# A change to a kernel

A Trainium2 kernel in raw Bass. Each change is traced through the code before it is run; then its result is given, and at the end why.

## The inputs

From the reference program:

~~~python
kernel_name = 'mk_perceiver_d1_seqx_r4_1ae3d5'
~~~

The reference program's inputs, by name, type and shape:

~~~text
x: float32 [2, 64, 256]
ctx_1024: float32 [2, 1024, 256]
L0_xattn_Wq: float32 [256, 1024]
L0_xattn_Wkv: float32 [256, 2048]
L0_xattn_null_key: float32 [64]
L0_xattn_null_value: float32 [64]
L0_xattn_Wout: float32 [1024, 256]
L0_xattn_bout: float32 [256]
L0_attn_Wq: float32 [256, 256]
L0_attn_Wk: float32 [256, 256]
L0_attn_Wv: float32 [256, 512]
L0_attn_Wg: float32 [256, 512]
L0_attn_Wgk1: float32 [256, 16]
L0_attn_Wgk2: float32 [16, 256]
L0_attn_bgk2: float32 [256]
L0_attn_Wo: float32 [512, 256]
L0_attn_g_norm_weight: float32 [128]
L0_ffn_wg: float32 [256, 8]
L0_ffn_fc1_w: float32 [8, 1024, 256]
L0_ffn_fc1_b: float32 [8, 1024]
L0_ffn_fc2_w: float32 [8, 1024, 256]
L0_ffn_fc2_b: float32 [8, 256]
L0_ffn_ln_gamma: float32 [256]
L0_ffn_ln_beta: float32 [256]
~~~

## The kernel

This version passes the check below. Parts that the changes do not touch are left out, as marked.

~~~python
from contextlib import ExitStack
import numpy as np
import concourse.bass as bass
from concourse import mybir
F32 = mybir.dt.float32
F32R = mybir.dt.float32r
BF16 = mybir.dt.bfloat16
U32 = mybir.dt.uint32
ALU = mybir.AluOpType
ACT = mybir.ActivationFunctionType
AX = mybir.AxisListType
P = 128
B, S, D = 2, 64, 256
NK = 1024
H, DH = 16, 64
INNER = H * DH
DC = D // P
CK = 256
NC = NK // CK
KT = CK // P
G = 2
HG = H // G
PG = HG // 2
NPAIR = H // 2
PK = PG // KT
LH, LDK, LDV, LR = 4, 64, 128, 16
LEVELS = [32, 16, 8, 4, 2, 1]
NL = len(LEVELS)
GATE_NORM = 16.0
E, FH = 8, 1024
FC = FH // P
N_TOK = B * S
CAP = 2 * int(1.25 * ((N_TOK + E - 1) // E))
SLOTS = 64
LN_EPS = 1e-5
GATE_EPS = 1.1920929e-07
assert B * S == P and CAP <= SLOTS
C_EYE, C_ONES, C_STRICT, C_IOTA8, C_FIRST, C_MASK, C_DECAY, C_SLOT = 0, 128, 256, 384, 392, 400, 784, 1552
C_WIDTH = C_SLOT + E * SLOTS
# ... lines 40 to 47 left out
    for n, half in enumerate(LEVELS):
        block, right = t // (2 * half), t // half % 2 == 1
        edge = block * 2 * half + half
        cols = t[right]
# ... lines 52 to 59 left out
def block_kernel(nc, a, out):
    with ExitStack() as whole:
        def sem(name):
            return whole.enter_context(nc.semaphore(name))
        def alloc(stack, name, shape, dt=F32):
            return stack.enter_context(nc.sbuf_tensor(name, shape, dt))
        ps = whole.enter_context(nc.psum_tensor("ps", [P, 8, 512], F32))
        def keep(name, shape, dt=F32):
            return alloc(whole, name, shape, dt)
        const = keep("const", [P, C_WIDTH])
# ... lines 70 to 99 left out
        attn_a = ExitStack()
        w_k_stage = alloc(attn_a, "w_k_stage", [P, G, DC, INNER // G])
        stage_t = alloc(attn_a, "stage_t", [P, 2, DC, CK])
        stage_n = alloc(attn_a, "stage_n", [P, 2, KT, D])
        w_k_h = alloc(attn_a, "w_k_h", [P, G, DC, INNER // G], F32R)
        w_k_l = alloc(attn_a, "w_k_l", [P, G, DC, INNER // G], F32R)
        ctxT_h = alloc(attn_a, "ctxT_h", [P, 2, DC, CK], F32R)
        ctxT_l = alloc(attn_a, "ctxT_l", [P, 2, DC, CK], F32R)
        keys = alloc(attn_a, "keys", [P, 2, PG, CK])
        ctx_h = alloc(attn_a, "ctx_h", [P, 2, KT, D], F32R)
        ctx_l = alloc(attn_a, "ctx_l", [P, 2, KT, D], F32R)
        NE = 4
        ex = alloc(attn_a, "ex", [P, NE, 512])
        ex_h = alloc(attn_a, "ex_h", [P, NE, 512], F32R)
        ex_l = alloc(attn_a, "ex_l", [P, NE, 512], F32R)
        q_blk = alloc(attn_a, "q_blk", [P, NPAIR, B, P])
        null_k = alloc(attn_a, "null_k", [P, P])
        null_kt = alloc(attn_a, "null_kt", [P, P])
        qT = alloc(attn_a, "qT", [P, NPAIR, P])
        alloc(attn_a, "rest_of_seven_experts", [P, 4864])
        attn_b = ExitStack()
        w_v = alloc(attn_b, "w_v", [P, DC, INNER])
        w_out = alloc(attn_b, "w_out", [P, FC, D])
        mixT = alloc(attn_b, "mixT", [P, DC, H, B, S])
        ex_sum = alloc(attn_b, "ex_sum", [P, H, B, S])
        w_q = mixT[:, 0].rearrange("p h b s -> p (h b s)").rearrange("p (c n) -> p c n", c=DC)
# ... lines 126 to 184 left out
        ld_ctxT = [sem(f"ld_ctxT{n}") for n in range(B * NC)]
# ... lines 186 to 194 left out
        var_ready = sem("var_ready")
        rstd_ready = sem("rstd_ready")
        xn_ready = sem("xn_ready")
        xnT_psum = sem("xnT_psum")
        xnT_ready = sem("xnT_ready")
        zero_ready = sem("zero_ready")
        q_blk_zero = sem("q_blk_zero")
        q_psum = sem("q_psum")
        q_tanh = sem("q_tanh")
        q_ready = sem("q_ready")
        nk_tanh = sem("nk_tanh")
        null_psum = sem("null_psum")
        null_ready = sem("null_ready")
        wk_high = sem("wk_high")
        wk_ready = sem("wk_ready")
        ctxT_high = sem("ctxT_high")
        ctxT_ready = sem("ctxT_ready")
        ctx_ready = sem("ctx_ready")
        k_psum = sem("k_psum")
        k_ready = sem("k_ready")
        s_psum = sem("s_psum")
        e_ready = sem("e_ready")
        el_ready = sem("el_ready")
        esum_ready = sem("esum_ready")
        mix_done = sem("mix_done")
        mixT_ready = sem("mixT_ready")
# ... lines 221 to 281 left out
        NU = len(units)
        STEPS = NU * KT
        AHEAD = KT + 1
        def mix_bank(half, g):
            return 2 * half + g
        K_BANK, S_BANK = 4, 6
        NULL_BANK = (3, 0)
        Y_BANK = (2, 5)
        def den_bank(g):
            return (4, 6)[g]
        def value_bank(g):
            return (5, 7)[g]
        def w_k_piece(w, i):
            return w[:, i // KT, :, (i % KT) * PK * P:(i % KT + 1) * PK * P]
        block = whole.enter_context(nc.Block())
        @block.sync
        def _(sp):
            def load_ctxT(n):
                if n >= 2:
                    sp.wait_ge(ctxT_ready, n - 1)
                cols = slice(n * CK, (n + 1) * CK)
                sp.dma_start(stage_t[:, n % 2], a["ctxT"][:, cols].rearrange("(c p) n -> p c n", p=P)).then_inc(ld_ctxT[n], 16)
            def load_ctx(n):
                if n >= 2:
                    sp.wait_ge(ctx_ready, n - 1)
                rows = slice(n * CK, (n + 1) * CK)
                sp.dma_start(stage_n[:, n % 2], a["ctx"][rows].rearrange("(t p) d -> p t d", p=P)).then_inc(ld_ctx[n], 16)
            def load_wk(i):
                sp.dma_start(w_k_piece(w_k_stage, i),
                             a["Wkv"][:, i * PK * P:(i + 1) * PK * P].rearrange("(c p) n -> p c n", p=P)).then_inc(ld_wk[i], 16)
            def chunked(name, p=P):
                return a[name].rearrange("(c p) n -> p c n", p=p)
            def in_each_row(name):
                return a[name].rearrange("(o d) -> o d", o=1).broadcast_to([P, a[name].shape[0]])
# ... lines 316 to 319 left out
            for half in range(2):
                cols = slice(half * 512, (half + 1) * 512)
                sp.dma_start(w_q[:, :, cols], chunked("Wq")[:, :, cols]).then_inc(ld_wq[half], 16)
            load_wk(1)
            sp.dma_start(null_k[:], a["null_k"]).then_inc(ld_null, 16)
# ... lines 325 to 330 left out
            sp.dma_start(const[:, C_STRICT:], a["const"][:, C_STRICT:]).then_inc(ld_const, 16)
            sp.dma_start(bout[:], in_each_row("bout")).then_inc(ld_small, 16)
            sp.dma_start(gamma[:], in_each_row("gamma")).then_inc(ld_small, 16)
            sp.dma_start(beta[:], in_each_row("beta")).then_inc(ld_small, 16)
            sp.dma_start(gnorm[:], in_each_row("gnorm")).then_inc(ld_small, 16)
            sp.dma_start(b1[:], a["b1"]).then_inc(ld_small, 16)
            for e in range(E):
                half = SLOTS * (e % 2)
                sp.dma_start(b2[half:half + SLOTS, e // 2, :],
                             a["b2"][e:e + 1, :].broadcast_to([SLOTS, D])).then_inc(ld_small, 16)
            sp.dma_start(w_v[:], a["Wkv"][:, INNER:2 * INNER].rearrange("(c p) n -> p c n", p=P)).then_inc(ld_wv, 16)
            sp.dma_start(w_out[:], chunked("Wout")).then_inc(ld_wv, 16)
            load_ctxT(2)
# ... lines 344 to 352 left out
            for n in range(3, B * NC):
                load_ctxT(n)
                load_ctx(n)
            for e in range(E):
                if e == 0:
                    sp.wait_ge(ctx_ready, B * NC)
                if e == 1:
                    sp.wait_ge(k_psum, STEPS)
                if e == 2:
                    sp.wait_ge(mix_done, STEPS)
                    sp.wait_ge(esum_ready, STEPS)
                if e == 7:
                    sp.wait_ge(wo_psum, 1)
# ... lines 366 to 369 left out
            sp.wait_ge(st_out, 16)
        @block.gpsimd
        def _(pool):
            nc.gpsimd.memset(warmer[:], 0.5).then_inc(warmer_ready, 1)
            nc.gpsimd.memset(minus_half[:], -0.5).then_inc(half_ready, 1)
            pool.wait_ge(half_ready, 1)
            for n in range(3):
                pool.wait_ge(var_ready, n + 1)
                nc.gpsimd.tensor_tensor(stat[:, n, 9:10], stat[:, n, 8:9], minus_half[:, 0:1], ALU.pow).then_inc(rstd_ready, 1)
                if n == 0:
                    nc.gpsimd.memset(ex_sum[:], 0.0).then_inc(zero_ready, 1)
                    pool.wait_ge(zero_ready, 1)
                    pool.wait_ge(null_ready, 2)
                    for r in range(2):
                        row = slice(64 * r, 64 * r + 1)
                        heads = ex_sum[row].rearrange("p (j r) b q -> p r j (b q)", r=2)[:, r]
                        nc.gpsimd.tensor_copy(heads, null_ex[row]).then_inc(null_sums, 1)
                    pool.wait_ge(null_sums, 2)
                    pool.wait_ge(ld_null_v, 16)
                    nc.gpsimd.tensor_scalar(null_ex[:], null_ex[:], null_v[:], None, ALU.mult).then_inc(null_values, 1)
                    pool.wait_ge(ld_const, 16)
                    nc.gpsimd.tensor_copy(strict_b[:], strict).then_inc(triangle_ready, 1)
                    nc.gpsimd.tensor_copy(ones_b[:], ones).then_inc(triangle_ready, 1)
                    pool.wait_ge(wo_psum, 1)
                    nc.gpsimd.memset(lowT[:], 1.0).then_inc(zero_ready, 1)
                    nc.gpsimd.memset(lqT[:], 0.0).then_inc(zero_ready, 1)
                if n == 1:
                    pool.wait_ge(qk_ready, 3)
                    for pair, first, last in ((1, 0, 4), (0, 4, NL), (1, 4, NL)):
                        pool.wait_ge(dec_ready, 2 if first == 0 else 3)
                        nc.gpsimd.tensor_tensor(kx[:, pair, first:last], decay[:, pair, first:last],
                                                lkT[:, pair].unsqueeze(1).broadcast_to([P, last - first, P]),
                                                ALU.mult).then_inc(kx_pool, 1)
                    pool.wait_ge(ms_ready, 1)
                    nc.gpsimd.tensor_tensor(lstat[:, 2], lstat[:, 1], minus_half[:], ALU.pow).then_inc(lr_ready, 1)
                if n == 2:
                    nc.gpsimd.memset(hT[:], 0.0).then_inc(zero_ready, 1)
            pool.wait_ge(var_ready, 4)
            nc.gpsimd.tensor_tensor(stat[:, 3, 9:10], stat[:, 3, 8:9], minus_half[:, 0:1], ALU.pow).then_inc(rstd_ready, 1)
        @block.scalar
        def _(act):
            seq = [0]
            def link(ins):
                seq[0] += 1
                ins.then_inc(act_seq, 1)
                act.wait_ge(act_seq, seq[0])
            def copy(dst, src, done):
                nc.scalar.activation(dst, src, ACT.Copy).then_inc(done, 1)
            def split_wk(i):
                act.wait_ge(ld_wk[i], 16)
                copy(w_k_piece(w_k_h, i), w_k_piece(w_k_stage, i), wk_high)
            def keys_tanh(kp):
                u, i = divmod(kp, KT)
                act.wait_ge(k_psum, kp + 1)
                if u >= 2:
                    act.wait_ge(s_psum, KT * (u - 1))
                src = ps[:, K_BANK + kp % 2].rearrange("p (j n) -> p j n", j=PK)
                nc.scalar.activation(keys[:, u % 2, PK * i:PK * (i + 1)], src, ACT.Tanh).then_inc(k_ready, 1)
            split_wk(0)
            act.wait_ge(ld_ctxT[0], 16)
            copy(ctxT_h[:, 0], stage_t[:, 0], ctxT_high)
            split_wk(1)
            act.wait_ge(ld_null, 16)
            nc.scalar.activation(null_kt[:], null_k[:], ACT.Tanh).then_inc(nk_tanh, 1)
            keys_tanh(0)
            for j in range(2):
                act.wait_ge(q_psum, j + 1)
                src = ps[:, 1 + j].rearrange("p (j t) -> p j t", t=P)
                nc.scalar.activation(qT[:, 4 * j:4 * j + 4], src, ACT.Tanh).then_inc(q_tanh, 1)
                split_wk(2 + j)
            keys_tanh(1)
            keys_tanh(2)
            for j in range(2):
                act.wait_ge(null_psum, j + 1)
                nc.scalar.activation(null_ex[:, 4 * j:4 * j + 4], ps[:, NULL_BANK[j]].rearrange("p (j t) -> p j t", t=P),
                                     ACT.Exp, scale=DH ** -0.5).then_inc(null_ready, 1)
            for s in range(STEPS):
                act.wait_ge(s_psum, s + 1)
                r = s % NE
                if s >= NE:
                    act.wait_ge(esum_ready, s - NE + 1)
                    act.wait_ge(mix_done, s - NE + 1)
                nc.scalar.activation(ex[:, r], ps[:, S_BANK + s % 2], ACT.Exp, scale=DH ** -0.5)
                nc.scalar.activation(ex_h[:, r], ps[:, S_BANK + s % 2], ACT.Exp, scale=DH ** -0.5).then_inc(e_ready, 1)
                if s + AHEAD < STEPS:
                    keys_tanh(s + AHEAD)
            act.preload_act_table_set("natural_log_exp_and_others")
            for g in range(G):
                act.wait_ge(mix_done, STEPS - (G - 1 - g) * KT)
                for half in range(DC):
                    copy(mixT[:, half, HG * g:HG * (g + 1), B - 1, :],
# ... lines 461 to 467 left out
            for pair in range(2):
                act.wait_ge(dec_psum, pair + 1)
                nc.scalar.activation(decay[:, pair, 0:4], ps[:, 6 + pair].rearrange("p (l t) -> p l t", t=P), ACT.Exp,
                                     scale=1.0 / GATE_NORM).then_inc(dec_ready, 1)
            act.wait_ge(dec_psum, 3)
            nc.scalar.activation(decay[:, :, 4:NL], ps[:, 2].rearrange("p (j l t) -> p j l t", j=2, t=P), ACT.Exp,
                                 scale=1.0 / GATE_NORM).then_inc(dec_ready, 1)
            act.preload_act_table_set("exp_and_others")
            act.wait_ge(v_psum, 1)
            copy(lv[:], ps[:, 4], v_ready)
            act.wait_ge(g_psum, 1)
            nc.scalar.activation(silu[:, 0], ps[:, 5], ACT.Tanh, scale=0.5).then_inc(gtanh_ready, 1)
            for h in range(LH):
                act.wait_ge(lo_psum, h // 2 + 1)
# ... lines 482 to 489 left out
            act.wait_ge(below_ready, 1)
            nc.scalar.activation(top_exp[:], below[:], ACT.Exp, accum_out=gate_sum[:, 0:1]).then_inc(top_exp_ready, 1)
            act.wait_ge(xd_psum, 1)
            copy(xd[:, :, 0:P], ps[:, 6, 0:DC * P].rearrange("p (c n) -> p c n", c=DC), xd_ready)
            for n in range(E // 2):
# ... lines 495 to 502 left out
                for half in range(2):
# ... lines 504 to 506 left out
                    nc.scalar.activation(ht[:, 4 * half:4 * half + 4], hu[:, 4 * half:4 * half + 4], ACT.Tanh,
                                         scale=0.5).then_inc(ht_ready, 1)
                if n == 0:
                    act.wait_ge(gatedT_psum, 1)
                    copy(gatedT[:], ps[:, 3].rearrange("p (n t) -> p n t", t=P), gatedT_ready)
        @block.vector
        def _(dve):
            V = nc.vector
            seq = [0]
            def link(ins):
                seq[0] += 1
                ins.then_inc(dve_seq, 1)
                dve.wait_ge(dve_seq, seq[0])
            def norm_stats(n, src):
                link(V.bn_stats(stat[:, n, 0:6], src))
                link(V.bn_aggr(stat[:, n, 6:8], stat[:, n, 0:6]))
                V.tensor_scalar(stat[:, n, 8:9], stat[:, n, 7:8], LN_EPS, None, ALU.add).then_inc(var_ready, 1)
            def normalise(n, dst, src):
                dve.wait_ge(rstd_ready, n + 1)
                return V.tensor_scalar(dst, src, stat[:, n, 6:7], stat[:, n, 9:10], ALU.subtract, ALU.mult)
            def low_part(dst, full, high):
                return V.tensor_tensor(dst, full, high.bitcast(F32), ALU.subtract)
            def split_wk(i):
                dve.wait_ge(wk_high, i + 1)
                low_part(w_k_piece(w_k_l, i), w_k_piece(w_k_stage, i), w_k_piece(w_k_h, i)).then_inc(wk_ready, 1)
            def split_ctxT(n):
                r = n % 2
                if n == 0:
                    dve.wait_ge(ctxT_high, 1)
                else:
                    dve.wait_ge(ld_ctxT[n], 16)
                    if n >= 2:
                        dve.wait_ge(k_psum, G * KT * (n - 1))
                    link(V.tensor_copy(ctxT_h[:, r], stage_t[:, r]))
                low_part(ctxT_l[:, r], stage_t[:, r], ctxT_h[:, r]).then_inc(ctxT_ready, 1)
            def split_ctx(n):
                r = n % 2
                dve.wait_ge(ld_ctx[n], 16)
                if n >= 2:
                    dve.wait_ge(mix_done, G * KT * (n - 1))
                link(V.tensor_copy(ctx_h[:, r], stage_n[:, r]))
                low_part(ctx_l[:, r], stage_n[:, r], ctx_h[:, r]).then_inc(ctx_ready, 1)
            def evacuate(u):
                b, c, g = units[u]
                dve.wait_ge(mix_done, KT * (u + 1))
                for half in range(DC):
                    V.tensor_copy(mixT[:, half, HG * g:HG * (g + 1), b, :],
                                  ps[:, mix_bank(half, g)].rearrange("p (h q) -> p h q", q=S)).then_inc(mixT_ready, 1)
            def add_to_sum(s):
                b, c, g = units[s // KT]
                total = ex_sum[:, HG * g:HG * (g + 1), b, :]
                if s == 0:
                    dve.wait_ge(null_sums, 2)
                else:
                    dve.wait_ge(esum_ready, s)
                V.tensor_tensor(total, total, ex[:, s % NE].rearrange("p (h q) -> p h q", q=S),
                                ALU.add).then_inc(esum_ready, 1)
            V.memset(q_blk[:], 0.0).then_inc(q_blk_zero, 1)
            dve.wait_ge(ld_x, 16)
            norm_stats(0, x0[:])
            normalise(0, xn[:], x0[:]).then_inc(xn_ready, 1)
            split_wk(0)
            split_ctxT(0)
            dve.wait_ge(xnT_psum, 1)
            V.tensor_copy(xnT[:], ps[:, 0, 0:DC * P].rearrange("p (c t) -> p c t", c=DC)).then_inc(xnT_ready, 1)
            split_wk(1)
            dve.wait_ge(q_blk_zero, 1)
            for j in range(2):
                for r in range(2):
                    rows, cols = slice(64 * r, 64 * r + 64), slice(S * r, S * r + S)
                    dve.wait_ge(q_tanh, j + 1)
                    V.tensor_copy(q_blk[rows, 4 * j:4 * j + 4, :, cols],
                                  qT[rows, 4 * j:4 * j + 4].rearrange("p j (b q) -> p j b q", b=B)).then_inc(q_ready, 1)
                split_wk(2 + j)
            split_ctx(0)
            split_ctxT(1)
            for s in range(STEPS):
                u, t = divmod(s, KT)
                b, c, g = units[u]
                r = s % NE
                dve.wait_ge(e_ready, s + 1)
                if s >= NE:
                    dve.wait_ge(mix_done, s - NE + 1)
                low_part(ex_l[:, r], ex[:, r], ex_h[:, r]).then_inc(el_ready, 1)
                if s == 1:
                    add_to_sum(0)
                if s >= 1:
                    add_to_sum(s)
                n = b * NC + c
                if t == 0 and g == G - 1 and n + 1 < B * NC:
                    split_ctx(n + 1)
                if t == KT - 1 and g == G - 1 and n + 2 < B * NC:
                    split_ctxT(n + 2)
                if t == 0 and u >= 2 and units[u - 2][1] == NC - 1:
                    evacuate(u - 2)
            dve.wait_ge(ld_small, 16 * (5 + E))
            V.tensor_tensor(x0[:], x0[:], bout[:], ALU.add).then_inc(x0_ready, 1)
            for g in range(G):
                dve.wait_ge(den_psum, g + 1)
                V.reciprocal(share[:, g], ps[:, den_bank(g)].rearrange("p (j t) -> p j t", t=P)).then_inc(share_ready, 1)
            dve.wait_ge(null_values, 1)
            for g in range(G):
# ... lines 609 to 612 left out
                dve.wait_ge(share_ready, g + 1)
                V.tensor_tensor(mine, mine, share[:, g], ALU.mult).then_inc(o_ready, 1)
            dve.wait_ge(wo_psum, 1)
            norm_stats(1, ps[:, 2, 0:D])
# ... lines 617 to 623 left out
            def scaled_queries(r):
                rows = slice(64 * r, 64 * r + 64)
                V.tensor_scalar(lqT[rows, :, r, :], qk[rows, 0], LDK ** -0.5, None, ALU.mult).then_inc(qk_ready, 1)
            scaled_queries(0)
            dve.wait_ge(gln_ready, 1)
            V.scalar_tensor_tensor(out=gate[:, 3], in0=ps[:, 3, D:2 * D], scalar=0.0, in1=gate[:, 2], op0=ALU.min,
                                   op1=ALU.subtract).then_inc(g_ready, 1)
            scaled_queries(1)
            V.tensor_copy(lkT[:], qk[:, 1]).then_inc(qk_ready, 1)
            dve.wait_ge(qk_ready, 3)
            def decayed_queries(pair, levels):
                for n in levels:
                    half = LEVELS[n]
                    right = lqT[:, pair].rearrange("p r (m w l) -> p r m w l", w=2, l=half)[:, :, :, 1, :]
                    dec = decay[:, pair, n].rearrange("p (m w l) -> p m w l", w=2, l=half)[:, :, 1, :]
                    dec = dec.unsqueeze(1).broadcast_to([P, 2, 64 // half, half])
                    V.tensor_tensor(qx[:, pair, n].rearrange("p r (m l) -> p r m l", l=half), right, dec,
                                    ALU.mult).then_inc(qx_ready, 1)
            dve.wait_ge(dec_ready, 1)
            V.tensor_tensor(kx[:, 0, 0:4], decay[:, 0, 0:4], lkT[:, 0].unsqueeze(1).broadcast_to([P, 4, P]),
                            ALU.mult).then_inc(kx_ready, 1)
            decayed_queries(0, range(4))
            dve.wait_ge(dec_ready, 2)
# ... lines 647 to 651 left out
            for pair in range(2):
                V.tensor_tensor(att[:, 2 * pair:2 * pair + 2], ps[:, 0, 256 * pair:256 * pair + 256].rearrange("p (h t) -> p h t", t=P),
                                eye.unsqueeze(1).broadcast_to([P, 2, P]), ALU.mult).then_inc(att_ready, 1)
            for n, half in enumerate(LEVELS):
                dve.wait_ge(lev_psum, 1 + n // 2)
                for pair in range(2):
# ... lines 658 to 662 left out
                    dve.wait_ge(att_ready, 2 * n + pair + 1)
                    V.copy_predicated(dst, mask, src).then_inc(att_ready, 1)
            dve.wait_ge(gtanh_ready, 1)
            link(V.scalar_tensor_tensor(out=silu[:, 1], in0=silu[:, 0], scalar=1.0, in1=ps[:, 5], op0=ALU.add,
# ... lines 667 to 703 left out
            def one_hot(cols):
                link(V.tensor_scalar(onehot[:, cols], slot_no[:, cols], slot[:, 0:1], None, ALU.is_equal))
                V.scalar_tensor_tensor(out=onehot[:, cols], in0=slot_no[:, cols], scalar=slot[:, 1:2],
                                       in1=onehot[:, cols].bitcast(F32), op0=ALU.is_equal, op1=ALU.add).then_inc(oh_ready, 1)
# ... lines 708 to 717 left out
            def gated_one_hot():
                for k in range(2):
                    ins = V.tensor_scalar(gated[:, k], slot_no, slot[:, k:k + 1], gates[:, k:k + 1], ALU.is_equal,
                                          ALU.mult)
                link(ins)
                V.tensor_tensor(gated[:, 0], gated[:, 0], gated[:, 1], ALU.add).then_inc(gated_ready, 1)
            dve.wait_ge(zero_ready, 4)
            def bias_and_silu(n):
# ... lines 726 to 734 left out
                for half in range(2):
# ... lines 736 to 739 left out
                    V.scalar_tensor_tensor(out=hT[:, n % 2, chunks, :, 0:CAP], in0=ht[:, chunks], scalar=1.0,
                                           in1=hu[:, chunks], op0=ALU.add, op1=ALU.mult).then_inc(hT_ready, 1)
            def rows_out(n):
                dve.wait_ge(y_psum, n + 1)
                if n >= 2:
                    dve.wait_ge(c_psum, n - 1)
                V.scalar_tensor_tensor(out=ysb[:, n % 2], in0=ps[:, Y_BANK[n % 2], 0:D], scalar=0.5, in1=b2[:, n],
                                       op0=ALU.mult, op1=ALU.add).then_inc(y_ready, 1)
            bias_and_silu(0)
            gated_one_hot()
# ... lines 750 to 762 left out
            V.scalar_tensor_tensor(out=fin[:, 1], in0=fin[:, 0], scalar=stat[:, 3, 9:10], in1=x2[:],
                                   op0=ALU.mult, op1=ALU.add).then_inc(out_ready, 1)
        @block.tensor
        def _(pe):
            MM = nc.tensor.matmul
            def warm(n, bank):
                for _ in range(n):
                    MM(ps[:, bank], warmer[:, 0:P], warmer[:], start=True, stop=True)
            def transpose_xn(n):
                pe.wait_ge(xn_ready, n + 1)
                for c in range(DC):
                    last = nc.tensor.transpose(ps[:, 0, c * P:(c + 1) * P], xn[:, c * P:(c + 1) * P], eye)
                last.then_inc(xnT_psum, 1)
            def split_product(dst, lhs, rhs, start, stop):
                parts = [(0, 0), (0, 1), (1, 0)]
                for m, (i, j) in enumerate(parts):
                    last = MM(dst, lhs[i], rhs[j], start=start and m == 0, stop=stop and m == len(parts) - 1)
                return last
            def project_keys(kp):
                u, i = divmod(kp, KT)
                b, c, g = units[u]
                n = b * NC + c
                pe.wait_ge(ctxT_ready, n + 1)
                pe.wait_ge(wk_ready, KT * g + i + 1)
                if kp >= 2:
                    pe.wait_ge(k_ready, kp - 1)
                for j in range(PK):
                    cols = slice((PK * i + j) * P, (PK * i + j + 1) * P)
                    for d in range(DC):
                        last = split_product(ps[:, K_BANK + kp % 2, j * CK:(j + 1) * CK],
                                             [w[:, g, d, cols] for w in (w_k_h, w_k_l)],
                                             [x[:, n % 2, d, :] for x in (ctxT_h, ctxT_l)], d == 0, d == DC - 1)
                last.then_inc(k_psum, 1)
            def scores(s):
                u, t = divmod(s, KT)
                b, c, g = units[u]
                pe.wait_ge(k_ready, KT * (u + 1))
                if s >= 2:
                    pe.wait_ge(e_ready, s - 1)
                for j in range(PG):
                    last = MM(ps[:, S_BANK + s % 2, j * P:(j + 1) * P], keys[:, u % 2, j, t * P:(t + 1) * P],
                              q_blk[:, g * PG + j, b, :], start=True, stop=True)
                last.then_inc(s_psum, 1)
            def weighted_sum(s):
                u, t = divmod(s, KT)
                b, c, g = units[u]
                n = b * NC + c
                pe.wait_ge(el_ready, s + 1)
                pe.wait_ge(ctx_ready, n + 1)
                if b == 1 and c == 0 and t == 0:
                    pe.wait_ge(mixT_ready, DC * (g + 1))
                for half in range(DC):
                    cols = slice(half * P, (half + 1) * P)
                    last = split_product(ps[:, mix_bank(half, g)], [x[:, n % 2, t, cols] for x in (ctx_h, ctx_l)],
                                         [x[:, s % NE, :] for x in (ex_h, ex_l)], c == 0 and t == 0,
                                         c == NC - 1 and t == KT - 1)
                last.then_inc(mix_done, 1)
            def denominators(g):
                pe.wait_ge(esum_ready, STEPS - (G - 1 - g) * KT)
                for j in range(PG):
                    for r in range(2):
                        h = HG * g + 2 * j + r
                        last = MM(ps[64 * r:64 * r + 64, den_bank(g), j * P:(j + 1) * P], ones[:, 0:DH],
                                  ex_sum[:, h].rearrange("p b q -> p (b q)"), start=True, stop=True)
                last.then_inc(den_psum, 1)
# ... lines 828 to 840 left out
            def output(g):
                if g == 0:
                    pe.wait_ge(x0_ready, 1)
                    pe.wait_ge(mixT_last, DC)
                    MM(ps[:, 2, 0:D], eye, x0[:], start=True, stop=False)
                pe.wait_ge(o_ready, g + 1)
                for n in range(4 * g, 4 * g + 4):
                    last = MM(ps[:, 2, 0:D], mixedT[:, n], w_out[:, n], start=False, stop=n == FC - 1)
                if g == G - 1:
                    last.then_inc(wo_psum, 1)
# ... lines 851 to 865 left out
            project_keys(1)
            pe.wait_ge(q_tanh, 2)
            pe.wait_ge(nk_tanh, 1)
            for j in range(2):
                MM(ps[:, NULL_BANK[j]], null_kt[:], qT[:, 4 * j:4 * j + 4].rearrange("p j t -> p (j t)"), start=True,
                   stop=True).then_inc(null_psum, 1)
            project_keys(2)
            pe.wait_ge(q_ready, 4)
            LAG = 2
            for s in range(STEPS):
                if s == LAG:
                    pe.wait_ge(null_ready, 2)
                scores(s)
                if s + AHEAD < STEPS:
                    project_keys(s + AHEAD)
                if s == STEPS - 1:
                    pe.wait_ge(k_ready, STEPS)
                    denominators(0)
                if s >= LAG:
                    weighted_sum(s - LAG)
            weighted_sum(STEPS - 2)
            pe.wait_ge(e_ready, STEPS)
            denominators(1)
            weighted_sum(STEPS - 1)
# ... lines 890 to 901 left out
            def queries_or_keys(w, weight):
                for j in range(2):
                    for c in range(DC):
                        last = MM(ps[:, 1, (2 * w + j) * P:(2 * w + j + 1) * P], weight[:, c, j * P:(j + 1) * P],
                                  xnT[:, c], start=c == 0, stop=c == DC - 1)
                return last
            queries_or_keys(0, w_lq)
            pe.wait_ge(low_ready, 1)
            MM(ps[:, 3, D:2 * D], lowT[0:LR + 1], w_gk2[0:LR + 1], start=True, stop=True).then_inc(logit_psum, 1)
            queries_or_keys(1, w_lk).then_inc(qk_psum, 1)
            MM(ps[:, 4], xnT[:, 0], w_lv[:, 0], start=True, stop=False)
            MM(ps[:, 5], xnT[:, 0], w_lg[:, 0], start=True, stop=False)
            pe.wait_ge(g_ready, 1)
            for pair in range(2):
                MM(ps[:, 6 + pair], gate[:, 3, pair * P:(pair + 1) * P], const[:, C_DECAY:C_DECAY + 4 * P], start=True,
                   stop=True).then_inc(dec_psum, 1)
            for pair in range(2):
                last = MM(ps[:, 2, 2 * pair * P:2 * (pair + 1) * P], gate[:, 3, pair * P:(pair + 1) * P],
# ... lines 920 to 924 left out
            last.then_inc(own_psum, 1)
            MM(ps[:, 4], xnT[:, 1], w_lv[:, 1], start=False, stop=True).then_inc(v_psum, 1)
            pe.wait_ge(dec_ready, 2)
            for n in range(NL):
# ... lines 929 to 941 left out
                if n % 2:
                    last.then_inc(lev_psum, 1)
            MM(ps[:, 5], xnT[:, 1], w_lg[:, 1], start=False, stop=True).then_inc(g_psum, 1)
            pe.wait_ge(v_ready, 1)
            for h in range(LH):
# ... lines 947 to 979 left out
            def dispatch(dst, c, cols):
                MM(dst, xn_h[:, c * P:(c + 1) * P], onehot[:, cols], start=True, stop=False)
                return MM(dst, xn_l[:, c * P:(c + 1) * P], onehot[:, cols], start=False, stop=True)
# ... lines 983 to 989 left out
            def up(n):
                for j in range(2):
                    pe.wait_ge(ld_exp[2 * n + j], 32)
                for half in range(2):
                    if n:
                        pe.wait_ge(hid_ready, 2 * (n - 1) + half + 1)
                    for c in range(DC):
                        for j in range(2):
                            e = 2 * n + j
                            last = MM(ps[SLOTS * j:SLOTS * (j + 1), half], xd[:, c, e * SLOTS:(e + 1) * SLOTS],
                                      w1[e][:, c, half * 512:(half + 1) * 512], start=c == 0, stop=c == DC - 1)
                    last.then_inc(f1_psum, 1)
            def turn(n):
                for half in range(2):
                    pe.wait_ge(hid_ready, 2 * n + half + 1)
                    if n:
                        pe.wait_ge(hu_ready, 2 * (n - 1) + half + 1)
                    for c in range(4):
                        last = nc.tensor.transpose(ps[:, 6 + half, c * P:(c + 1) * P],
                                                   hid[:, (4 * half + c) * P:(4 * half + c + 1) * P], eye)
                    last.then_inc(hidT_psum, 1)
            def down(n):
                pe.wait_ge(hT_ready, 2 * n + 2)
                if n >= 2:
                    pe.wait_ge(y_ready, n - 1)
                for c in range(FC):
                    for j in range(2):
                        last = MM(ps[SLOTS * j:SLOTS * (j + 1), Y_BANK[n % 2], 0:D], hT[:, n % 2, c, j], w2[2 * n + j][:, c],
                                  start=c == 0, stop=c == FC - 1)
                last.then_inc(y_psum, 1)
            def combine(n):
                pe.wait_ge(y_ready, n + 1)
                if n == 0:
                    pe.wait_ge(gatedT_ready, 1)
                MM(ps[:, 4, 0:D], gatedT[:, n], ysb[:, n % 2], start=False, stop=n == E // 2 - 1).then_inc(c_psum, 1)
# ... lines 1025 to 1048 left out
_PLAIN = {
# ... lines 1050 to 1054 left out
def kernel(**inputs):
# ... lines 1056 to 1068 left out
    arrays["null_k"], arrays["null_v"] = null_k, np.tile(v["L0_xattn_null_value"], 2)[:, None]
# ... lines 1070 to 1072 left out
    for name, x in arrays.items():
        feed[f"in_{name}"] = x = np.ascontiguousarray(x)
        a[name] = nc.dram_tensor(f"in_{name}", x.shape, mybir.dt.from_np(x.dtype), kind="ExternalInput").ap()
    out = nc.dram_tensor("out_x", (P, D), F32, kind="ExternalOutput").ap()
# ... lines 1077 to 1080 left out
~~~

## The check

Each version is built for the chip and then run in the instruction-level simulator with its race detector on. The run must end, and the outputs must be finite and agree with the reference within bounds. A version can fail by a data race, a semaphore race, a deadlock, NaN or inf, wrong values, a read of memory that it has not written, or a refusal by the build. The simulator fills memory that was never written with NaN and refuses most reads of bytes that still belong to an earlier tile. The race detector takes semaphore waits and drains, with what follows from them, as order. Queue order serves between TensorE's matmuls and transposes, except in the row-tile case below; on another engine it does not order a compute instruction's write after an earlier compute instruction's read, whatever the distance. It also counts as data races, when nothing orders them, two engines on one PSUM bank and 32-partition quadrant, reads included; two matmuls from different row tiles of one tiling mode into one bank and quadrant; and two Pool instructions in which different Q7 cores both read or both write the same 16 partitions, the cores being counted from each operand's start partition. A wait on an engine's compute instruction covers its earlier compute instructions. Most reads of SBUF or PSUM bytes last written under another tensor's name are refused, padding included.

## Change 1, to the kernel above

~~~diff
--- before.py
+++ after.py
@@ -5,6 +5,7 @@
 F32 = mybir.dt.float32
 F32R = mybir.dt.float32r
 BF16 = mybir.dt.bfloat16
+F16 = mybir.dt.float16
 U32 = mybir.dt.uint32
 ALU = mybir.AluOpType
 ACT = mybir.ActivationFunctionType
@@ -24,6 +25,8 @@
 NPAIR = H // 2
 PK = PG // KT
 LH, LDK, LDV, LR = 4, 64, 128, 16
+UNIT = 1024.0
+SCORE_SCALE = DH ** -0.5 / UNIT ** 2
 LEVELS = [32, 16, 8, 4, 2, 1]
 NL = len(LEVELS)
 GATE_NORM = 16.0
@@ -105,18 +108,18 @@
         w_k_l = alloc(attn_a, "w_k_l", [P, G, DC, INNER // G], F32R)
         ctxT_h = alloc(attn_a, "ctxT_h", [P, 2, DC, CK], F32R)
         ctxT_l = alloc(attn_a, "ctxT_l", [P, 2, DC, CK], F32R)
-        keys = alloc(attn_a, "keys", [P, 2, PG, CK])
+        keys = alloc(attn_a, "keys", [P, 2, PG, 2, CK], F16)
         ctx_h = alloc(attn_a, "ctx_h", [P, 2, KT, D], F32R)
         ctx_l = alloc(attn_a, "ctx_l", [P, 2, KT, D], F32R)
         NE = 4
-        ex = alloc(attn_a, "ex", [P, NE, 512])
         ex_h = alloc(attn_a, "ex_h", [P, NE, 512], F32R)
         ex_l = alloc(attn_a, "ex_l", [P, NE, 512], F32R)
-        q_blk = alloc(attn_a, "q_blk", [P, NPAIR, B, P])
+        q_split = alloc(attn_a, "q_split", [P, G, 2, PG, P], F16)
+        q_two = alloc(attn_a, "q_two", [P, G, 2, 2, PG, P], F16)
         null_k = alloc(attn_a, "null_k", [P, P])
         null_kt = alloc(attn_a, "null_kt", [P, P])
         qT = alloc(attn_a, "qT", [P, NPAIR, P])
-        alloc(attn_a, "rest_of_seven_experts", [P, 4864])
+        alloc(attn_a, "rest_of_seven_experts", [P, 5888])
         attn_b = ExitStack()
         w_v = alloc(attn_b, "w_v", [P, DC, INNER])
         w_out = alloc(attn_b, "w_out", [P, FC, D])
@@ -198,19 +201,25 @@
         xnT_psum = sem("xnT_psum")
         xnT_ready = sem("xnT_ready")
         zero_ready = sem("zero_ready")
-        q_blk_zero = sem("q_blk_zero")
+        q_high = sem("q_high")
+        q_low = sem("q_low")
         q_psum = sem("q_psum")
         q_tanh = sem("q_tanh")
-        q_ready = sem("q_ready")
+        ld_q = [sem(f"ld_q{g}") for g in range(G)]
         nk_tanh = sem("nk_tanh")
         null_psum = sem("null_psum")
         null_ready = sem("null_ready")
         wk_high = sem("wk_high")
-        wk_ready = sem("wk_ready")
+        wk_ready = [sem(f"wk_ready{i}") for i in range(G * KT)]
         ctxT_high = sem("ctxT_high")
         ctxT_ready = sem("ctxT_ready")
+        first_high = sem("first_high")
+        first_ready = sem("first_ready")
+        ctx_high = sem("ctx_high")
         ctx_ready = sem("ctx_ready")
         k_psum = sem("k_psum")
+        k_tanh = sem("k_tanh")
+        k_high = sem("k_high")
         k_ready = sem("k_ready")
         s_psum = sem("s_psum")
         e_ready = sem("e_ready")
@@ -298,7 +307,10 @@
         def _(sp):
             def load_ctxT(n):
                 if n >= 2:
-                    sp.wait_ge(ctxT_ready, n - 1)
+                    if n == 2:
+                        sp.wait_ge(first_ready, 1)
+                    else:
+                        sp.wait_ge(ctxT_ready, n - 2)
                 cols = slice(n * CK, (n + 1) * CK)
                 sp.dma_start(stage_t[:, n % 2], a["ctxT"][:, cols].rearrange("(c p) n -> p c n", p=P)).then_inc(ld_ctxT[n], 16)
             def load_ctx(n):
@@ -334,6 +346,14 @@
             sp.dma_start(beta[:], in_each_row("beta")).then_inc(ld_small, 16)
             sp.dma_start(gnorm[:], in_each_row("gnorm")).then_inc(ld_small, 16)
             sp.dma_start(b1[:], a["b1"]).then_inc(ld_small, 16)
+            def spread_queries(g):
+                sp.wait_ge(q_low, g + 1)
+                for r in range(2):
+                    for half in range(2):
+                        sp.dma_start(q_two[64 * half:64 * half + 64, g, r],
+                                     q_split[64 * r:64 * r + 64, g]).then_inc(ld_q[g], 16)
+            spread_queries(0)
+            spread_queries(1)
             for e in range(E):
                 half = SLOTS * (e % 2)
                 sp.dma_start(b2[half:half + SLOTS, e // 2, :],
@@ -356,6 +376,7 @@
             for e in range(E):
                 if e == 0:
                     sp.wait_ge(ctx_ready, B * NC)
+                    sp.wait_ge(ctxT_ready, B * NC - 1)
                 if e == 1:
                     sp.wait_ge(k_psum, STEPS)
                 if e == 2:
@@ -373,18 +394,38 @@
             nc.gpsimd.memset(warmer[:], 0.5).then_inc(warmer_ready, 1)
             nc.gpsimd.memset(minus_half[:], -0.5).then_inc(half_ready, 1)
             pool.wait_ge(half_ready, 1)
+            def low_part(dst, full, high):
+                return nc.gpsimd.tensor_tensor(dst, full, high.bitcast(F32), ALU.subtract)
+            def low_wk(i):
+                pool.wait_ge(wk_high, i + 1)
+                low_part(w_k_piece(w_k_l, i), w_k_piece(w_k_stage, i), w_k_piece(w_k_h, i)).then_inc(wk_ready[i], 1)
+            def low_ctxT(n):
+                pool.wait_ge(ctxT_high, n)
+                low_part(ctxT_l[:, n % 2], stage_t[:, n % 2], ctxT_h[:, n % 2]).then_inc(ctxT_ready, 1)
+            def low_ctx(n):
+                pool.wait_ge(ctx_high, n + 1)
+                low_part(ctx_l[:, n % 2], stage_n[:, n % 2], ctx_h[:, n % 2]).then_inc(ctx_ready, 1)
             for n in range(3):
                 pool.wait_ge(var_ready, n + 1)
                 nc.gpsimd.tensor_tensor(stat[:, n, 9:10], stat[:, n, 8:9], minus_half[:, 0:1], ALU.pow).then_inc(rstd_ready, 1)
                 if n == 0:
                     nc.gpsimd.memset(ex_sum[:], 0.0).then_inc(zero_ready, 1)
+                    low_wk(2)
+                    low_wk(3)
+                    low_ctxT(1)
                     pool.wait_ge(zero_ready, 1)
+                    pool.wait_ge(ctxT_ready, 1)
                     pool.wait_ge(null_ready, 2)
                     for r in range(2):
                         row = slice(64 * r, 64 * r + 1)
                         heads = ex_sum[row].rearrange("p (j r) b q -> p r j (b q)", r=2)[:, r]
                         nc.gpsimd.tensor_copy(heads, null_ex[row]).then_inc(null_sums, 1)
                     pool.wait_ge(null_sums, 2)
+                    low_ctx(0)
+                    for n in range(1, B * NC):
+                        low_ctx(n)
+                        if n + 1 < B * NC:
+                            low_ctxT(n + 1)
                     pool.wait_ge(ld_null_v, 16)
                     nc.gpsimd.tensor_scalar(null_ex[:], null_ex[:], null_v[:], None, ALU.mult).then_inc(null_values, 1)
                     pool.wait_ge(ld_const, 16)
@@ -423,11 +464,17 @@
                 act.wait_ge(k_psum, kp + 1)
                 if u >= 2:
                     act.wait_ge(s_psum, KT * (u - 1))
-                src = ps[:, K_BANK + kp % 2].rearrange("p (j n) -> p j n", j=PK)
-                nc.scalar.activation(keys[:, u % 2, PK * i:PK * (i + 1)], src, ACT.Tanh).then_inc(k_ready, 1)
+                full = ps[:, K_BANK + kp % 2]
+                nc.scalar.activation(full, full, ACT.Tanh).then_inc(k_tanh, 1)
+                act.wait_ge(k_tanh, kp + 1)
+                for r in range(2):
+                    rows = slice(64 * r, 64 * r + 64)
+                    nc.scalar.activation(keys[rows, u % 2, PK * i:PK * (i + 1), r],
+                                         full[rows].rearrange("p (j n) -> p j n", j=PK), ACT.Copy,
+                                         scale=UNIT).then_inc(k_high, 1)
             split_wk(0)
             act.wait_ge(ld_ctxT[0], 16)
-            copy(ctxT_h[:, 0], stage_t[:, 0], ctxT_high)
+            copy(ctxT_h[:, 0], stage_t[:, 0], first_high)
             split_wk(1)
             act.wait_ge(ld_null, 16)
             nc.scalar.activation(null_kt[:], null_k[:], ACT.Tanh).then_inc(nk_tanh, 1)
@@ -438,19 +485,19 @@
                 nc.scalar.activation(qT[:, 4 * j:4 * j + 4], src, ACT.Tanh).then_inc(q_tanh, 1)
                 split_wk(2 + j)
             keys_tanh(1)
-            keys_tanh(2)
             for j in range(2):
                 act.wait_ge(null_psum, j + 1)
                 nc.scalar.activation(null_ex[:, 4 * j:4 * j + 4], ps[:, NULL_BANK[j]].rearrange("p (j t) -> p j t", t=P),
                                      ACT.Exp, scale=DH ** -0.5).then_inc(null_ready, 1)
+            keys_tanh(2)
             for s in range(STEPS):
                 act.wait_ge(s_psum, s + 1)
                 r = s % NE
                 if s >= NE:
-                    act.wait_ge(esum_ready, s - NE + 1)
                     act.wait_ge(mix_done, s - NE + 1)
-                nc.scalar.activation(ex[:, r], ps[:, S_BANK + s % 2], ACT.Exp, scale=DH ** -0.5)
-                nc.scalar.activation(ex_h[:, r], ps[:, S_BANK + s % 2], ACT.Exp, scale=DH ** -0.5).then_inc(e_ready, 1)
+                full = ps[:, S_BANK + s % 2]
+                nc.scalar.activation(ex_h[:, r], full, ACT.Exp, scale=SCORE_SCALE)
+                nc.scalar.activation(full, full, ACT.Exp, scale=SCORE_SCALE).then_inc(e_ready, 1)
                 if s + AHEAD < STEPS:
                     keys_tanh(s + AHEAD)
             act.preload_act_table_set("natural_log_exp_and_others")
@@ -528,24 +575,33 @@
                 return V.tensor_tensor(dst, full, high.bitcast(F32), ALU.subtract)
             def split_wk(i):
                 dve.wait_ge(wk_high, i + 1)
-                low_part(w_k_piece(w_k_l, i), w_k_piece(w_k_stage, i), w_k_piece(w_k_h, i)).then_inc(wk_ready, 1)
-            def split_ctxT(n):
-                r = n % 2
-                if n == 0:
-                    dve.wait_ge(ctxT_high, 1)
-                else:
-                    dve.wait_ge(ld_ctxT[n], 16)
-                    if n >= 2:
-                        dve.wait_ge(k_psum, G * KT * (n - 1))
-                    link(V.tensor_copy(ctxT_h[:, r], stage_t[:, r]))
-                low_part(ctxT_l[:, r], stage_t[:, r], ctxT_h[:, r]).then_inc(ctxT_ready, 1)
-            def split_ctx(n):
-                r = n % 2
+                low_part(w_k_piece(w_k_l, i), w_k_piece(w_k_stage, i), w_k_piece(w_k_h, i)).then_inc(wk_ready[i], 1)
+            def high_ctxT(n):
+                dve.wait_ge(ld_ctxT[n], 16)
+                if n >= 2:
+                    dve.wait_ge(k_psum, G * KT * (n - 1))
+                V.tensor_copy(ctxT_h[:, n % 2], stage_t[:, n % 2]).then_inc(ctxT_high, 1)
+            def high_ctx(n):
                 dve.wait_ge(ld_ctx[n], 16)
                 if n >= 2:
                     dve.wait_ge(mix_done, G * KT * (n - 1))
-                link(V.tensor_copy(ctx_h[:, r], stage_n[:, r]))
-                low_part(ctx_l[:, r], stage_n[:, r], ctx_h[:, r]).then_inc(ctx_ready, 1)
+                V.tensor_copy(ctx_h[:, n % 2], stage_n[:, n % 2]).then_inc(ctx_high, 1)
+            def split_queries(g):
+                dve.wait_ge(q_tanh, g + 1)
+                full = qT[:, PG * g:PG * (g + 1)]
+                V.tensor_scalar(q_split[:, g, 0], full, UNIT, None, ALU.mult).then_inc(q_high, 1)
+                dve.wait_ge(q_high, g + 1)
+                V.scalar_tensor_tensor(out=q_split[:, g, 1], in0=full, scalar=UNIT, in1=q_split[:, g, 0], op0=ALU.mult,
+                                       op1=ALU.subtract).then_inc(q_low, 1)
+            def low_keys(kp):
+                u, i = divmod(kp, KT)
+                for r in range(2):
+                    mine, other = slice(64 * r, 64 * r + 64), slice(64 - 64 * r, 128 - 64 * r)
+                    dve.wait_ge(k_high, 2 * kp + r + 1)
+                    V.scalar_tensor_tensor(out=keys[other, u % 2, PK * i:PK * (i + 1), r],
+                                           in0=ps[mine, K_BANK + kp % 2].rearrange("p (j n) -> p j n", j=PK), scalar=UNIT,
+                                           in1=keys[mine, u % 2, PK * i:PK * (i + 1), r], op0=ALU.mult,
+                                           op1=ALU.subtract).then_inc(k_ready, 1)
             def evacuate(u):
                 b, c, g = units[u]
                 dve.wait_ge(mix_done, KT * (u + 1))
@@ -559,27 +615,23 @@
                     dve.wait_ge(null_sums, 2)
                 else:
                     dve.wait_ge(esum_ready, s)
-                V.tensor_tensor(total, total, ex[:, s % NE].rearrange("p (h q) -> p h q", q=S),
+                V.tensor_tensor(total, total, ps[:, S_BANK + s % 2].rearrange("p (h q) -> p h q", q=S),
                                 ALU.add).then_inc(esum_ready, 1)
-            V.memset(q_blk[:], 0.0).then_inc(q_blk_zero, 1)
             dve.wait_ge(ld_x, 16)
             norm_stats(0, x0[:])
             normalise(0, xn[:], x0[:]).then_inc(xn_ready, 1)
             split_wk(0)
-            split_ctxT(0)
+            dve.wait_ge(first_high, 1)
+            low_part(ctxT_l[:, 0], stage_t[:, 0], ctxT_h[:, 0]).then_inc(first_ready, 1)
             dve.wait_ge(xnT_psum, 1)
             V.tensor_copy(xnT[:], ps[:, 0, 0:DC * P].rearrange("p (c t) -> p c t", c=DC)).then_inc(xnT_ready, 1)
             split_wk(1)
-            dve.wait_ge(q_blk_zero, 1)
-            for j in range(2):
-                for r in range(2):
-                    rows, cols = slice(64 * r, 64 * r + 64), slice(S * r, S * r + S)
-                    dve.wait_ge(q_tanh, j + 1)
-                    V.tensor_copy(q_blk[rows, 4 * j:4 * j + 4, :, cols],
-                                  qT[rows, 4 * j:4 * j + 4].rearrange("p j (b q) -> p j b q", b=B)).then_inc(q_ready, 1)
-                split_wk(2 + j)
-            split_ctx(0)
-            split_ctxT(1)
+            split_queries(0)
+            high_ctxT(1)
+            low_keys(0)
+            split_queries(1)
+            low_keys(1)
+            high_ctx(0)
             for s in range(STEPS):
                 u, t = divmod(s, KT)
                 b, c, g = units[u]
@@ -587,16 +639,20 @@
                 dve.wait_ge(e_ready, s + 1)
                 if s >= NE:
                     dve.wait_ge(mix_done, s - NE + 1)
-                low_part(ex_l[:, r], ex[:, r], ex_h[:, r]).then_inc(el_ready, 1)
+                low_part(ex_l[:, r], ps[:, S_BANK + s % 2], ex_h[:, r]).then_inc(el_ready, 1)
                 if s == 1:
                     add_to_sum(0)
                 if s >= 1:
                     add_to_sum(s)
+                if s == 0:
+                    low_keys(2)
+                if s + AHEAD < STEPS:
+                    low_keys(s + AHEAD)
                 n = b * NC + c
                 if t == 0 and g == G - 1 and n + 1 < B * NC:
-                    split_ctx(n + 1)
+                    high_ctx(n + 1)
                 if t == KT - 1 and g == G - 1 and n + 2 < B * NC:
-                    split_ctxT(n + 2)
+                    high_ctxT(n + 2)
                 if t == 0 and u >= 2 and units[u - 2][1] == NC - 1:
                     evacuate(u - 2)
             dve.wait_ge(ld_small, 16 * (5 + E))
@@ -782,10 +838,13 @@
                 u, i = divmod(kp, KT)
                 b, c, g = units[u]
                 n = b * NC + c
-                pe.wait_ge(ctxT_ready, n + 1)
-                pe.wait_ge(wk_ready, KT * g + i + 1)
+                if n == 0:
+                    pe.wait_ge(first_ready, 1)
+                else:
+                    pe.wait_ge(ctxT_ready, n)
+                pe.wait_ge(wk_ready[KT * g + i], 1)
                 if kp >= 2:
-                    pe.wait_ge(k_ready, kp - 1)
+                    pe.wait_ge(k_ready, 2 * (kp - 1))
                 for j in range(PK):
                     cols = slice((PK * i + j) * P, (PK * i + j + 1) * P)
                     for d in range(DC):
@@ -796,12 +855,18 @@
             def scores(s):
                 u, t = divmod(s, KT)
                 b, c, g = units[u]
-                pe.wait_ge(k_ready, KT * (u + 1))
+                pe.wait_ge(k_ready, 2 * KT * (u + 1))
+                if u < G:
+                    pe.wait_ge(ld_q[g], 64)
                 if s >= 2:
-                    pe.wait_ge(e_ready, s - 1)
+                    pe.wait_ge(el_ready, s - 1)
+                    pe.wait_ge(esum_ready, s - 1)
                 for j in range(PG):
-                    last = MM(ps[:, S_BANK + s % 2, j * P:(j + 1) * P], keys[:, u % 2, j, t * P:(t + 1) * P],
-                              q_blk[:, g * PG + j, b, :], start=True, stop=True)
+                    for r in range(2):
+                        for part in range(2):
+                            last = MM(ps[:, S_BANK + s % 2, (2 * j + r) * S:(2 * j + r + 1) * S],
+                                      keys[:, u % 2, j, r, t * P:(t + 1) * P],
+                                      q_two[:, g, r, part, j, b * S:(b + 1) * S], start=part == 0, stop=part == 1)
                 last.then_inc(s_psum, 1)
             def weighted_sum(s):
                 u, t = divmod(s, KT)
@@ -870,7 +935,6 @@
                 MM(ps[:, NULL_BANK[j]], null_kt[:], qT[:, 4 * j:4 * j + 4].rearrange("p j t -> p (j t)"), start=True,
                    stop=True).then_inc(null_psum, 1)
             project_keys(2)
-            pe.wait_ge(q_ready, 4)
             LAG = 2
             for s in range(STEPS):
                 if s == LAG:
@@ -879,7 +943,7 @@
                 if s + AHEAD < STEPS:
                     project_keys(s + AHEAD)
                 if s == STEPS - 1:
-                    pe.wait_ge(k_ready, STEPS)
+                    pe.wait_ge(k_ready, 2 * STEPS)
                     denominators(0)
                 if s >= LAG:
                     weighted_sum(s - LAG)
~~~

### Trace

**Step 1. Hunks, in order.**
- Constants: `F16`, `UNIT = 1024.0`, `SCORE_SCALE`.
- SBUF: `keys` gets an r dimension and F16. `ex` and `q_blk` go. `q_split` and `q_two` (F16) come. The spare allocation grows by 1024 fp32.
- Semaphores: `q_high`, `q_low`, `ld_q[g]`, `wk_ready[i]`, `first_high`, `first_ready`, `ctx_high`, `k_tanh`, `k_high` come; `q_blk_zero` and `q_ready` go.
- SP: `load_ctxT` waits, `spread_queries`, and one extra wait before expert 0.
- Pool: `low_wk`, `low_ctxT`, `low_ctx`, and a wait on `ctxT_ready`.
- ACT: tanh in place in K_BANK, scaled copies to `keys`, `keys_tanh(2)` moved, exponentials into `ex_h` and in place in S_BANK, `esum_ready` wait removed.
- DVE: `high_*`, `split_queries`, `low_keys`; `low_part` and `add_to_sum` now read S_BANK.
- PE: new waits; `scores` with two fp16 products per head.

**Step 2. Space.** `keys` was 2·4·256·4 = 8192 bytes and is now 2·4·2·256·2 = 8192. `ex` (8192) and `q_blk` (8192) are removed. `q_split` is 2048·2 = 4096, `q_two` is 4096·2 = 8192, and the spare adds 4096. The net change is 0 bytes.

**Step 3. Do the new queries and keys compute the same scores?** ACT writes `keys[rows, ..., r]` with the high part for rows 64r..64r+63, and DVE writes `keys[other, ..., r]` with the low part of the same rows. The DMAs put `q_split[64r..]` in both halves of `q_two[:, g, r]`. The contraction over 128 rows gives (Kh+Kl)·q_part, and `part` sums both query parts. The output column is (2j+r)·64 + s, as before. Scale 1024² is undone by `SCORE_SCALE`. fp16 holds 1024 and residues under 1. A later `start` clears bits of the bank, not data, and each earlier column group is already finished. Values agree.

**Step 4. Who writes the new tensors first?** `q_split[:, g, 0]` is followed by `dve.wait_ge(q_high, g + 1)` before its read, and SP waits `q_low`. PE waits `ld_q[g]` at 64 = four DMAs, for u = 0 and 1. Closed.

**Step 5. K_BANK.** For kp=0, `k_psum` 1 lets ACT do tanh in place, and `act.wait_ge(k_tanh, kp + 1)` precedes the copies. DVE r=0 reads partitions 0–63 after `k_high` 1 while ACT may read 64–127, which are different quadrants. DVE r=1 waits for 2. PE rewrites the bank at kp=2 after `k_ready` 2, at kp=31 after 60, which covers kp=29. `keys` slot u%2 is rewritten at u=2 after `s_psum` 2. No conflict.

**Step 6. Pool.** The inner `for n in range(1, B * NC)` leaves n = 7; then `if n == 1` and `if n == 2` are false, and the outer loop assigns n anew. The row copies at partition 64 run on core 0 where `low_ctxT(1)` used core 4; `pool.wait_ge(ctxT_ready, 1)` orders them, and `null_sums` 2 orders `low_ctx(0)` after.

**Step 7. Staging.** `load_ctxT(2)` waits `first_ready`, which follows both readers of slot 0. `load_ctxT(3)` waits `ctxT_ready` 1 (chunk 1), and the last, n=7, waits 5 (chunk 5). `ctxT_l` for n=2 follows `ctxT_high` 2, which follows `k_psum` 4. `ctx_l` follows `mix_done` 4(n-1) likewise. Expert 0 covers the stages and waits 8 and 7; expert 1 covers `w_k_h`, `w_k_l` and waits `k_psum`; the rest wait for the mixing and sums.

**Step 8. Can it lock?** `scores(0)` needs `k_ready` 4, from `low_keys(0)` and `(1)`, both before the DVE loop. `project_keys(2)` needs `k_ready` 2 and `wk_ready[2]` from Pool, which waits `wk_high` 3. DVE at s=0 does `low_keys(2)` and `(3)`; ACT supplies `keys_tanh(3)` after its s=0 exponentials, and PE issued `project_keys(3)` after `scores(0)`. `scores(2)` needs `k_ready` 8, `el_ready` 1, `esum_ready` 1; the last comes at DVE s=1 after `null_sums` 2, which rests on `null_ready` 2 before the ACT loop. A middle trip, s=10: `project_keys(13)` (chunk 3) needs `ctxT_ready` 3, from `high_ctxT(3)` at DVE s=7. At s=31, `k_ready` 64 is reached at DVE s=28. No cycle in printed lines. The SP order in left-out lines is not decidable.

**Step 9. S_BANK across engines.** PE rewrites bank s%2 at s=2 after `el_ready` 1 and `esum_ready` 1, so DVE's two reads of step 0 are past. `denominators(1)` on bank 6 waits `esum_ready` 32, beyond the reads of step 30. Closed.

**Step 10. S_BANK inside ACT.** The lines are:
`nc.scalar.activation(ex_h[:, r], full, ACT.Exp, scale=SCORE_SCALE)`
`nc.scalar.activation(full, full, ACT.Exp, scale=SCORE_SCALE).then_inc(e_ready, 1)`.
At s=0 the first reads all of bank 6 and the second overwrites all of bank 6. Is there an order between that read and that write? The first carries no increment, and no wait stands between them. Before the change both instructions only read PSUM, and they wrote different tensors, so nothing was needed. The check states that queue order on an engine other than TensorE does not order a write after an earlier read. The Trainium skill's PSUM page calls the ScalarE queue strict FIFO, and its ScalarE page says that back-to-back ACTIVATEs overlap by about 93 ns; neither states that the read is complete before the next write.

**Step 11. Could a later wait cover the pair?** `e_ready` comes from the second instruction, so it orders only what follows both. The earlier `s_psum` and `mix_done` waits precede both. The kernel's own Pool code puts `pool.wait_ge(null_sums, 2)` between a read of `null_ex` and its in-place overwrite; the tanh pair in K_BANK has `k_tanh`. Here no counterpart exists, at s=0, 1 and every step to 31.

**Step 12. Weighing.** Operands, space, values, staging and cross-engine counts hold in the printed lines. The unordered read and overwrite of S_BANK on ScalarE is present on every schedule, first at step 0. The forecast is a data race there, reported by the detector, before any numeric comparison matters.

Verdict before the run: it fails with a data race (chance of passing: 5 in 100).

### Result

The version passed the check. It also gave the right result on a Trainium2 chip.

## Why change 1 passed

A near version failed with a semaphore race:

~~~text
SemaphoreRace: Pool (I-158) increments semaphore 161:wk_ready from 2 to 3 and is not ordered after PE (I-1265)'s wait for it >= 2, which can be met by DVE (I-663) (incremented it to 2) and also by this update: on hardware the wait may pass after either.
~~~

From that version to this one (the hunks that bear on the fault; 7 others are left out):

~~~diff
--- before.py
+++ after.py
@@ -211,7 +211,9 @@
         null_ready = sem("null_ready")
         wk_high = sem("wk_high")
-        wk_ready = sem("wk_ready")
+        wk_ready = [sem(f"wk_ready{i}") for i in range(G * KT)]
         ctxT_high = sem("ctxT_high")
         ctxT_ready = sem("ctxT_ready")
+        first_high = sem("first_high")
+        first_ready = sem("first_ready")
         ctx_high = sem("ctx_high")
         ctx_ready = sem("ctx_ready")
@@ -394,7 +399,7 @@
             def low_wk(i):
                 pool.wait_ge(wk_high, i + 1)
-                low_part(w_k_piece(w_k_l, i), w_k_piece(w_k_stage, i), w_k_piece(w_k_h, i)).then_inc(wk_ready, 1)
+                low_part(w_k_piece(w_k_l, i), w_k_piece(w_k_stage, i), w_k_piece(w_k_h, i)).then_inc(wk_ready[i], 1)
             def low_ctxT(n):
-                pool.wait_ge(ctxT_high, n + 1)
+                pool.wait_ge(ctxT_high, n)
                 low_part(ctxT_l[:, n % 2], stage_t[:, n % 2], ctxT_h[:, n % 2]).then_inc(ctxT_ready, 1)
             def low_ctx(n):
@@ -570,5 +576,5 @@
             def split_wk(i):
                 dve.wait_ge(wk_high, i + 1)
-                low_part(w_k_piece(w_k_l, i), w_k_piece(w_k_stage, i), w_k_piece(w_k_h, i)).then_inc(wk_ready, 1)
+                low_part(w_k_piece(w_k_l, i), w_k_piece(w_k_stage, i), w_k_piece(w_k_h, i)).then_inc(wk_ready[i], 1)
             def high_ctxT(n):
                 dve.wait_ge(ld_ctxT[n], 16)
@@ -833,6 +839,9 @@
                 b, c, g = units[u]
                 n = b * NC + c
-                pe.wait_ge(ctxT_ready, n + 1)
-                pe.wait_ge(wk_ready, KT * g + i + 1)
+                if n == 0:
+                    pe.wait_ge(first_ready, 1)
+                else:
+                    pe.wait_ge(ctxT_ready, n)
+                pe.wait_ge(wk_ready[KT * g + i], 1)
                 if kp >= 2:
                     pe.wait_ge(k_ready, 2 * (kp - 1))
~~~

The place most easily broken is the handover of the four `w_k_l` pieces. DVE produces pieces 0 and 1, Pool produces 2 and 3, and nothing orders `low_wk(2)` after DVE's second piece. In the near version both engines raised one `wk_ready`. PE's wait for 2, before `project_keys(1)`, could then be met by Pool's increment while piece 1 was unfinished. The message says this: Pool (I-158) takes the count from 2 to 3, unordered with PE (I-1265)'s wait, which DVE (I-663) can also meet. Now `wk_ready[i]` has one producer and one increment, and PE waits on `pe.wait_ge(wk_ready[KT * g + i], 1)`. PE also waits on `first_ready` for chunk 0, apart from `ctxT_ready`. The deciding rule, as the message shows it, is that an increment which a wait does not count but which could stand in for one that it counts must be ordered after that wait or after the increments that it counts.

The pair of exponentials on S_BANK has no wait between them. The detector accepted them, although the check's wording on a write after an earlier read suggests otherwise. A likely reason is that the second instruction reads the same bytes as it overwrites them. No message confirms this, and the correct chip run is one observation.

The trace in hindsight. Steps 10 and 11 led to the wrong forecast, which step 12 states as a data race that the detector reports. They took `nc.scalar.activation(full, full, ACT.Exp, scale=SCORE_SCALE)` after the `ex_h` exponential for a certain race. The check's queue sentence supports that reading, but the result contradicts it for this pair.

Step 11's comparisons were unsound. `k_tanh` protects copies that read what the tanh wrote, which is a read after a write. On Pool, the copies read single rows of `null_ex`, not the whole that the overwrite reads; for the copy at partition 64, which is counted from another start than the full `null_ex` overwrite, `null_sums` also orders different Q7 cores. Neither shows that two full-width ScalarE instructions need a wait.

No step asked which engines increment each semaphore. Step 8 used `wk_ready[2]` only for deadlock. DVE's `split_wk(0)` and `split_wk(1)`, set beside Pool's `low_wk(2)` and `low_wk(3)`, show why separate semaphores are needed. The counts in steps 5, 7 and 8 hold on recounting.

To carry over. When a change moves some producers of a counted semaphore to another engine, list every incrementer and check that each increment which a wait does not count is ordered after that wait or after the increments that it counts. Do not rank a same-queue ScalarE read followed by an in-place read-and-write of exactly the same bytes as certain to be flagged.
